# A change to a kernel

A Trainium2 kernel in raw Bass. Each change is traced through the code before it is run; then its result is given, and at the end why.

## The inputs

From the reference program:

~~~python
kernel_name = 'mk_gnn_ffn_d1_gnn_r8_e8e657'
~~~

The reference program's inputs, by name, type and shape:

~~~text
x: float32 [1250, 768]
src: int32 [40000]
dst: int32 [40000]
L0_gnn_W1: float32 [768, 1024]
L0_gnn_a_src1: float32 [4, 256]
L0_gnn_a_dst1: float32 [4, 256]
L0_gnn_b1: float32 [1024]
L0_gnn_g1: float32 [1024]
L0_gnn_be1: float32 [1024]
L0_gnn_Wr1: float32 [768, 1024]
L0_gnn_br1: float32 [1024]
L0_gnn_W2: float32 [1024, 768]
L0_gnn_a_src2: float32 [1, 768]
L0_gnn_a_dst2: float32 [1, 768]
L0_gnn_b2: float32 [768]
L0_gnn_g2: float32 [768]
L0_gnn_be2: float32 [768]
L0_gnn_Wr2: float32 [1024, 768]
L0_gnn_br2: float32 [768]
L0_ffn_Wqk: float32 [768, 1536]
L0_ffn_bqk: float32 [1536]
L0_ffn_Wv: float32 [3, 768, 256]
L0_ffn_bv: float32 [3, 256]
L0_ffn_conv_w: float32 [256, 1, 3]
L0_ffn_conv_b: float32 [256]
L0_ffn_glob: float32 [4, 256]
L0_ffn_pos_bias: float32 [64, 64]
L0_ffn_Wg1: float32 [768, 32]
L0_ffn_bg1: float32 [32]
L0_ffn_Wg2: float32 [32, 3]
L0_ffn_bg2: float32 [3]
L0_ffn_Wp: float32 [768, 768]
L0_ffn_bp: float32 [768]
~~~

## The kernel

This version passes the check below. Parts that the changes do not touch are left out, as marked.

~~~python
import concourse.bass as bass
from concourse import mybir
from contextlib import ExitStack
FP32 = mybir.dt.float32
FP32R = mybir.dt.float32r
FP16 = mybir.dt.float16
BF16 = mybir.dt.bfloat16
I32 = mybir.dt.int32
U16 = mybir.dt.uint16
ALU = mybir.AluOpType
ACT = mybir.ActivationFunctionType
AX = mybir.AxisListType
NODES, C_IN = 1250, 768
P = 128
NB = 10
NPAD = NB * P
KT = C_IN // P
# ... lines 18 to 26 left out
EXPERTS, HD = 3, 256
GATE = 32
LN_EPS = 1e-5
SLOPE = 0.2
ABSENT = -1.0e30
BANK = 512
class Chain:
    def __init__(self, eng, sem, links=0, turn=0):
        self.eng, self.sem, self.links, self.turn, self.n = eng, sem, links, turn, 0
    def __call__(self, instruction):
        instruction.then_inc(self.sem, 1)
        self.n += 1
        self.eng.wait_ge(self.sem, self.turn * self.links + self.n)
    def end(self):
        assert self.n == self.links, self.n
def scope(nc, ctx):
    sems = []
    def clear():
        if sems:
            with nc.Block() as block:
                @block.gpsimd
                def _(pool):
                    nc.clear_and_free_semaphores(sems)
    ctx.callback(clear)
    def sb(name, shape, dt):
        return ctx.enter_context(nc.sbuf_tensor(name, shape, dt))
    def ps(name, shape, dt=FP32):
        return ctx.enter_context(nc.psum_tensor(name, shape, dt))
    def sem(name):
        sems.append(nc.alloc_semaphore(name))
        return sems[-1]
    return sb, ps, sem
def blocks_by_two(eng):
    with eng.Fori(0, NB // 2) as turn:
        for u in (0, 1):
            yield turn * 2 + u, u, turn
def x_loads(b, u):
    return (b - u) * 8 + 16
def one_ahead(eng, early, late, done=0, peel=False):
    if not done:
        early(0, 0)
    if peel:
        for b in (0, 1):
            early(b + 1, 1 - b)
            late(b, b)
    with eng.Fori(1 if peel else 0, NB // 2 - 1) as turn:
        early(turn * 2 + 1, 1)
        late(turn * 2, 0)
        early(turn * 2 + 2, 0)
        late(turn * 2 + 1, 1)
    early(NB - 1, 1)
    late(NB - 2, 0)
    late(NB - 1, 1)
class PartedWeight:
# ... lines 81 to 113 stand in the diff
        src_i, dst_i = sb("src_i", [P, CHUNKS], I32), sb("dst_i", [P, CHUNKS], I32)
        src_f, dst_f = sb("src_f", [P, CHUNKS], FP32), sb("dst_f", [P, CHUNKS], FP32)
        block_i, block_f = sb("block_i", [P, CHUNKS], I32), sb("block_f", [P, CHUNKS], BF16)
        span, span_all = sb("span", [P, 2, GROUPS], FP32), sb("span_all", [P, 2, GROUPS], FP32)
        block_ids = sb("block_ids", [1, NB, GROUPS], BF16)
        upward, downward = sb("upward", [1, NB, GROUPS], BF16), sb("downward", [1, NB, GROUPS], BF16)
        above, member = sb("above", [1, NB, GROUPS], BF16), sb("member", [1, NB, GROUPS], BF16)
        node_ids = sb("node_ids", [P, NPAD], FP16)
        row = sb("row", [1, 4, NB], FP32)
        table = sb("table", [1, NB], I32)
        shifted = sb("shifted", [P, NPAD + (NB - 1) * P], BF16)
        AT = (NB - 1) * P
        src_hot = sb("src_hot", [P, SLOTS, GROUP, NPAD], BF16)
        dst_hot = sb("dst_hot", [P, SLOTS, GROUP, P], BF16)
        minus_dst, one = sb("minus_dst", [P, CHUNKS], FP32), sb("one", [P, 1], FP32)
        distance = sb("distance", [P, SLOTS, GROUP, P], BF16)
        count_t = [sb(f"count_t{u}", [P, NPAD], U16) for u in (0, 1)]
        raw_w = [sb(f"raw_w{u}", [P, w.shape[1]], FP32)[:, :] for u in (0, 1)]
        parted = PartedWeight(sem, "weight", w, raw_w, w_parts, w.shape[0] // P)
        sums = [ps(f"sums{u}", [P, 3 * BANK]) for u in (0, 1)]
        stored = [sem(f"stored{u}") for u in (0, 1)]
        edges_in, consts, ids_ready = sem("edges_in"), sem("consts"), sem("ids_ready")
        span_ready, span_reduced, table_ready = sem("span_ready"), sem("span_reduced"), sem("table_ready")
        hot_ready, slots_free = sem("hot_ready"), sem("slots_free")
        distance_ready, dst_ready, minus_ready = sem("distance_ready"), sem("dst_ready"), sem("minus_ready")
        sums_free, order = sem("sums_free"), sem("order0")
        block = ctx.enter_context(nc.Block())
        def bounds(eng, b):
            entry = eng.value_load(table[0:1, bass.ds(b, 1)], min_val=0, max_val=NB * GROUPS * DIGIT ** 2 - 1)
            return [nc.s_assert_within(eng.snap(digit), 0, most,
                                       skip_runtime_bounds_check_because="the table is made of such digits")
                    for digit, most in ((entry % DIGIT, GROUPS - 1), (entry // DIGIT % DIGIT, GROUPS),
                                        (entry // DIGIT ** 2, GROUPS * (NB - 1)))]
        def group_of(eng, first, i):
            return bass.ds(nc.s_assert_within(
                eng.snap(first + i), 0, GROUPS - 1,
                skip_runtime_bounds_check_because="the table's ends lie within the groups"), 1)
        def by_group(t):
            return t[:, :].rearrange("p (g c) -> p g c", c=GROUP)
        @block.sync
        def _(sp):
            sp.dma_start(src_i[:, :], src).then_inc(edges_in, 16)
            sp.dma_start(dst_i[:, :], dst).then_inc(edges_in, 16)
            parted.load(sp)
            for u in (0, 1):
                sp.sem_inc(stored[u], 16)
            for b, u, _ in blocks_by_two(sp):
                sp.wait_ge(sums_free, b + 3)
                sp.dma_start(counts[bass.ds(b, 1), :, :].rearrange("b p s -> (b p) s"), count_t[u][:, :]
                             ).then_inc(stored[u], 16)
            for u in (0, 1):
                sp.wait_ge(stored[u], 16 * (NB // 2 + 1))
        @block.gpsimd
        def _(pool):
# ... lines 168 to 185 left out
            parted.low(pool)
        @block.vector
        def _(dve):
# ... lines 189 to 205 left out
            for i, number in enumerate((upward, downward)):
# ... lines 207 to 222 left out
            with dve.Fori(0, NB) as b:
                first, groups, before = bounds(dve, b)
                with dve.Fori(0, groups) as i:
# ... lines 226 to 240 left out
        def _(pe):
# ... lines 242 to 244 left out
            for b, u, _ in blocks_by_two(pe):
# ... lines 246 to 252 left out
                with pe.Fori(0, groups) as i:
# ... lines 254 to 264 left out
        def _(act):
            act.sem_inc(sums_free, 2)
            parted.high(act)
# ... lines 268 to 270 left out
            def destinations(b, u):
                first, groups, before = bounds(act, b)
                with act.Fori(0, groups) as i:
# ... lines 274 to 276 left out
                    act.wait_ge(slots_free, turn + 1)
                    for j in range(GROUP - 1):
                        last = act.activation(
                            distance[:, slot, j, :], node_ids[:, bass.ds(b * P, P)].unsqueeze(1),
                            ACT.Square, bias=by_group(minus_dst)[:, group, j])
                    last.then_inc(distance_ready, 1)
                    act.wait_ge(distance_ready, turn + 1)
                    act.activation(dst_hot[:, slot, 0:GROUP - 1, :], distance[:, slot, 0:GROUP - 1, :],
                                   ACT.Relu, bias=one[:, :], scale=-1.0).then_inc(dst_ready, 1)
                return before, before + groups
            def take(b, u, groups_done):
                act.wait_ge(slots_free, groups_done + SLOTS)
                act.wait_ge(stored[u], x_loads(b, u))
                act.activation(count_t[u][:, :], sums[u][:, 0:NPAD], ACT.Copy).then_inc(sums_free, 1)
            destinations(0, 0)
            with act.Fori(0, NB // 2 - 1) as turn:
                for u in (0, 1):
                    before, _ = destinations(turn * 2 + u + 1, 1 - u)
                    take(turn * 2 + u, u, before)
            before, after = destinations(NB - 1, 1)
            take(NB - 2, 0, before)
            take(NB - 1, 1, after)
def split_wait(eng, passed):
    eng.sem_inc(passed, 1)
def normalize(nc, dve, pool_sems, link, value, stats, out, width):
    stats_ready, root_ready, passed, count = pool_sems
    parts = width // 2 if width // 2 <= BANK else BANK
    n = width // parts
    for i in range(n):
        link(dve.bn_stats(stats[:, 8 + 6 * i:14 + 6 * i], value[:, i * parts:(i + 1) * parts]))
    split_wait(dve, passed)
    dve.bn_aggr(stats[:, 0:2], stats[:, 8:8 + 6 * n]).then_inc(stats_ready, 1)
    dve.wait_ge(root_ready, count)
    return dve.tensor_scalar(out, value, stats[:, 0:1], stats[:, 3:4], ALU.subtract, ALU.mult)
def root(nc, pool, stats, eps_half, chain):
    chain(pool.tensor_tensor(stats[:, 2:3], stats[:, 1:2], eps_half[:, 0:1], ALU.add))
    return pool.tensor_tensor(stats[:, 3:4], stats[:, 2:3], eps_half[:, 1:2], ALU.pow)
def split_products(a, b):
    if len(a) == 1:
        return [(a[0], b[0])]
    return [(a[0], b[0]), (a[0], b[1]), (a[1], b[0])]
def project(nc, kt, heads, width, normalized, x, residual, weights, skips, w_skip, b_skip, a_src, a_dst, ident,
            ones, eps_half, xl, src_row, dst_col, skip):
    F, C = heads * width, kt * P
    PARTS = [(n, min(BANK, F - n)) for n in range(0, F, BANK)]
    with ExitStack() as ctx:
        sb, ps, sem = scope(nc, ctx)
        L = f"_p{heads}"
        skip_bias = sb("skip_bias" + L, [P, F], FP32)
        att = sb("att" + L, [P, 2, F], FP32)
        xt = [sb(f"xt{L}{u}", [P, C], FP32) for u in (0, 1)]
        xT = [[sb(f"xT{part}{L}{u}", [P, kt, P], FP32R) for part in (0, 1)] for u in (0, 1)]
        stats = [sb(f"stats{L}{u}", [P, 24], FP32) for u in (0, 1)]
        terms = [sb(f"terms{L}{u}", [P, 2 * heads], FP32) for u in (0, 1)]
# ... lines 331 to 337 stand in the diff
        ps_a = ps("ps_a" + L, [P, BANK])
        (rows_in, x_free, stats_ready, root_ready, pool_order, xn_ready, turned, high_moved, xT_moved,
         product, product_free, low_kept, skipped, skip_free, terms_done, diag_ready, row_ready, row_free,
         biased, order, passed) = (
            sem(n + L) for n in (
                "rows_in", "x_free", "stats_ready", "root_ready", "pool_order", "xn_ready", "turned",
                "high_moved", "xT_moved", "product", "product_free", "low_kept", "skipped", "skip_free",
                "terms_done", "diag_ready", "row_ready", "row_free", "biased", "order", "passed"))
        x_in, res_in, skip_out = ([sem(f"{n}{L}{u}") for u in (0, 1)] for n in ("x_in", "res_in", "skip_out"))
        block = ctx.enter_context(nc.Block())
        def rows_of(dram, b):
            return dram[bass.ds(b, 1), :, :].rearrange("b p c -> (b p) c")
        @block.sync
        def _(sp):
            def load_rows(b, u):
                sp.wait_ge(x_free, b + 1)
                sp.dma_start(xt[u][:, :], rows_of(x, b)).then_inc(x_in[u], 16)
            for b in (0, 1):
                load_rows(b, b)
            parted.load(sp)
            with sp.Fori(1, NB // 2) as turn:
                for u in (0, 1):
                    load_rows(turn * 2 + u, u)
# ... lines 361 to 366 stand in the diff
                for b, u, _ in blocks_by_two(pool):
                    chain = Chain(pool, pool_order, 1, b)
                    pool.wait_ge(stats_ready, b + 1)
# ... lines 370 to 376 stand in the diff
                    pool.wait_ge(res_in[u], x_loads(b, u))
                    pool.tensor_tensor(out[u][:, :], out[u][:, :], skip_bias[:, :], ALU.add).then_inc(biased, 1)
        @block.vector
        def _(dve):
            if normalized:
                dve.sem_inc(x_free, 2)
            def norm(b, u):
                if normalized:
                    link = Chain(dve, order, 2, b)
                    dve.wait_ge(x_in[u], x_loads(b, u))
                    normalize(nc, dve, (stats_ready, root_ready, passed, b + 1), link, xt[u][:, :], stats[u],
                              xt[u][:, :], C).then_inc(xn_ready, 1)
                    link.end()
            def low_part(b, u):
                dve.wait_ge(high_moved, b + 1)
                dve.tensor_tensor(xT[u][1][:, :, :], ps_t[:, 0:C].rearrange("p (k c) -> p k c", k=kt),
                                  xT[u][0][:, :, :], ALU.subtract).then_inc(xT_moved, 1)
            def finish(b, u):
                dve.wait_ge(product, b + 1)
                for h in range(heads):
                    for i in (0, 1):
                        last = dve.tensor_tensor_reduce(
                            out=unused[:, i, h, :], in0=ps_w[:, h * width:(h + 1) * width],
                            in1=att[:, i, h * width:(h + 1) * width], scale=1.0, scalar=0.0, op0=ALU.mult,
                            op1=ALU.add, accum_out=terms[u][:, i * heads + h:i * heads + h + 1])
                last.then_inc(terms_done, 1)
                dve.wait_ge(terms_done, b + 1)
                dve.tensor_copy(dst_col[:, bass.ds(b, 1), :], terms[u][:, heads:2 * heads].unsqueeze(1))
                for h in range(heads):
                    last = dve.tensor_scalar(diag[u][:, h, :], ident[:, :], terms[u][:, h:h + 1], None, ALU.mult)
                last.then_inc(diag_ready, 1)
                if len(xl) == 2:
                    dve.wait_ge(low_kept, b + 1)
                    dve.tensor_tensor(xl[1][:, bass.ds(b, 1), :], ps_w[:, 0:F].unsqueeze(1),
                                      xl[0][:, bass.ds(b, 1), :], ALU.subtract).then_inc(product_free, 1)
                dve.wait_ge(skipped, b + 1)
                if residual is None:
                    dve.wait_ge(skip_out[u], x_loads(b, u))
                    dve.tensor_tensor(out[u][:, :], ps_s[:, 0:F], skip_bias[:, :], ALU.add).then_inc(skip_free, 1)
                else:
                    dve.wait_ge(biased, b + 1)
                    dve.tensor_tensor(out[u][:, :], ps_s[:, 0:F], out[u][:, :], ALU.add).then_inc(skip_free, 1)
            norm(0, 0)
            norm(1, 1)
            low_part(0, 0)
            parted.low(dve)
            dve.wait_ge(rows_in, 48)
            with dve.Fori(0, NB // 2 - 1) as turn:
                for u in (0, 1):
                    b = turn * 2 + u
                    low_part(b + 1, 1 - u)
                    norm(b + 2, u)
                    finish(b, u)
            low_part(NB - 1, 1)
            finish(NB - 2, 0)
            finish(NB - 1, 1)
        @block.scalar
        def _(act):
            act.sem_inc(xT_moved, 1)
            act.sem_inc(product_free, 1)
            act.sem_inc(skip_free, 1)
            act.sem_inc(row_free, 1)
            def move_xT(b, u):
                act.wait_ge(turned, b + 3)
                act.activation(xT[u][0][:, :, :], ps_t[:, 0:C].rearrange("p (k c) -> p k c", k=kt), ACT.Copy).then_inc(high_moved, 1)
            def keep(b, u):
                act.wait_ge(terms_done, b + 1)
                act.activation(xl[0][:, bass.ds(b, 1), :], ps_w[:, 0:F].unsqueeze(1), ACT.Copy
                               ).then_inc(product_free if len(xl) == 1 else low_kept, 1)
                act.wait_ge(row_ready, b + 1)
                act.activation(src_row[:, :, bass.ds(b * P, P)], ps_a[:, 0:heads * P].rearrange("p (h c) -> p h c", h=heads),
                               ACT.Copy).then_inc(row_free, 1)
                act.wait_ge(skip_free, b + 2)
                act.dma_start(rows_of(skip, b), out[u][:, :]).then_inc(skip_out[u], 16)
            move_xT(0, 0)
            parted.high(act)
            for u in (0, 1):
                act.sem_inc(skip_out[u], 16)
            one_ahead(act, move_xT, keep, done=1)
            for u in (0, 1):
                act.wait_ge(skip_out[u], 16 * (NB // 2 + 1))
        @block.tensor
        def _(pe):
            pe.sem_inc(turned, 2)
            def transposes(b, u):
                if normalized:
                    pe.wait_ge(xn_ready, b + 1)
                else:
                    pe.wait_ge(x_in[u], x_loads(b, u))
                pe.wait_ge(xT_moved, b + 1)
                for k in range(kt):
                    last = pe.transpose(ps_t[:, k * P:(k + 1) * P], xt[u][:, k * P:(k + 1) * P], ident[:, :])
                last.then_inc(turned, 1)
                pe.wait_ge(turned, b + 3)
                pe.sem_inc(x_free, 1)
            def products(b, u):
                pe.wait_ge(xT_moved, b + 2)
                for to, of, free, done in ((ps_w, weights, product_free, product), (ps_s, skips, skip_free, skipped)):
                    pe.wait_ge(free, b + 1)
                    if of is skips and isinstance(b, int) and b == 0:
                        parted.wait(pe)
                    pairs = split_products(xT[u], of)
                    for n, wide in PARTS:
                        for k in range(kt):
                            for i, (left, right) in enumerate(pairs):
                                last = pe.matmul(to[:, n:n + wide], left[:, k, :], right[:, k, n:n + wide],
                                                 start=(k == 0 and i == 0), stop=(k == kt - 1 and i == len(pairs) - 1))
                    last.then_inc(done, 1)
                pe.wait_ge(diag_ready, b + 1)
                pe.wait_ge(row_free, b + 1)
                pe.matmul(ps_a[:, 0:heads * P], ones[:, :], diag[u][:, :, :].rearrange("p h c -> p (h c)"),
                          start=True, stop=True).then_inc(row_ready, 1)
            if not normalized:
                pe.sem_inc(x_free, 2)
            one_ahead(pe, transposes, products, peel=True)
def attend(nc, heads, width, relu, counts, xl, src_row, dst_col, bias, gain, shift, eps_half, ident, skip, out,
           next_weight=None, next_parts=None):
    UNITS = 2 * heads
    F = heads * width
    BANKS = -(-F // BANK)
    PER_UNIT = -(-width // BANK)
    PER_BANK = max(1, BANK // width)
    SPLIT = len(xl) == 2
    def staged(eng, steps):
        longest = max(lag for lag, _ in steps)
        def tick(turn, j, first=-longest, end=UNITS):
            for lag, step in steps:
                k = j - lag
                if first <= k < end:
                    step(turn * 2 + k // heads, k % heads, turn * UNITS + k, k % UNITS)
        peeled = -(-longest // UNITS)
        for turn in range(peeled):
            for j in range(UNITS):
                tick(turn, j, first=-turn * UNITS)
        with eng.Fori(peeled, NB // 2) as turn:
# ... lines 512 to 521 left out
    with ExitStack() as ctx:
        sb, ps, sem = scope(nc, ctx)
        L = f"_{heads}"
        rows = sb("rows" + L, [P, 3, F], FP32)
        bias_row, gain_row, shift_row = (rows[:, i, :] for i in range(3))
        edge_t = [sb(f"edge_t{L}{u}", [P, NPAD], U16) for u in (0, 1)]
        absent = sb("absent" + L, [P, NPAD], FP32)
        present = [sb(f"present{L}{u}", [P, NPAD], FP32) for u in (0, 1)]
        steep = [sb(f"steep{L}{u}", [P, NPAD], FP32) for u in (0, 1)]
        flat = [sb(f"flat{L}{u}", [P, NPAD], FP32) for u in (0, 1)]
        weight = [sb(f"weight{L}{u}", [P, NPAD], FP32) for u in (0, 1)]
        weight_T = [[sb(f"weight_T{part}{L}{u}", [P, NB, P], FP32R if SPLIT else FP32)
                     for part in range(len(xl))] for u in (0, 1)]
        cols = [sb(f"cols{L}{u}", [P, 5], FP32) for u in (0, 1)]
        total, inverse = sb("total" + L, [P, UNITS], FP32), sb("inverse" + L, [P, UNITS], FP32)
        h = [sb(f"h{L}{u}", [P, F], FP32) for u in (0, 1)]
        skip_t = [sb(f"skip_t{L}{u}", [P, F], FP32) for u in (0, 1)]
        stats = [sb(f"stats{L}{u}", [P, 24], FP32) for u in (0, 1)]
        ps_t = [ps(f"ps_t{L}{u}", [P, 3 * BANK]) for u in (0, 1)]
        ps_o = ps("ps_o" + L, [P, 2 * BANK])
        (rows_in, absent_ready, present_ready, order_max, max_ready, steep_ready, flat_ready, larger_ready,
         weight_ready, order_total, inverse_ready, turned, high_ready, T_ready, summed, sums_free, biased,
         order_stats, passed, stats_ready, pool_order, root_ready, scaled_out, gained, shifted_out, h_free,
         h_ready) = (
            sem(n + L) for n in (
                "rows_in", "absent_ready", "present_ready", "order_max", "max_ready", "steep_ready",
                "flat_ready", "larger_ready", "weight_ready", "order_total", "inverse_ready", "turned",
                "high_ready", "T_ready", "summed", "sums_free", "biased", "order_stats", "passed",
                "stats_ready", "pool_order", "root_ready", "scaled_out", "gained", "shifted_out", "h_free",
                "h_ready"))
        skip_in = [sem(f"skip_in{L}{u}") for u in (0, 1)]
        h_out = [sem(f"h_out{L}{u}") for u in (0, 1)]
        edges_in = [sem(f"edges_in{L}{u}") for u in (0, 1)]
        parted = None
        if next_weight is not None:
            assert next_weight.shape[0] // P == NB - 2
            raw_w = [sb(f"raw_next{u}", [P, next_weight.shape[1]], FP32)[:, :] for u in (0, 1)]
            parted = PartedWeight(sem, "next_weight", next_weight, raw_w, next_parts, NB - 2)
        block = ctx.enter_context(nc.Block())
        @block.sync
        def _(sp):
# ... lines 563 to 569 left out
            for i, r in enumerate((bias, gain, shift)):
                sp.dma_start(rows[:, i, :], r.partition_broadcast(P)).then_inc(rows_in, 16)
            if parted:
                sp.sem_inc(parted.split, 2)
            with sp.Fori(1, NB // 2) as turn:
                for u in (0, 1):
# ... lines 576 to 579 left out
                    if parted:
                        parted.load_tile(sp, b - 2, u)
# ... lines 582 to 584 left out
        def _(pool):
            pool.wait_ge(rows_in, 48)
            def finish(b, u, then_bias):
                if not relu:
                    chain = Chain(pool, pool_order, 1, b)
                    pool.wait_ge(stats_ready, b + 1)
                    root(nc, pool, stats[u], eps_half, chain).then_inc(root_ready, 1)
                    chain.end()
                    pool.wait_ge(skip_in[u], x_loads(b, u))
# ... lines 594 to 596 left out
                chain = Chain(pool, pool_order, 3, b)
                pool.wait_ge(stats_ready, b + 1)
# ... lines 599 to 601 left out
                pool.tensor_tensor(stats[u][:, 5:6], stats[u][:, 4:5], eps_half[:, 2:3], ALU.mult).then_inc(root_ready, 1)
# ... lines 603 to 611 left out
            with pool.Fori(0, NB // 2 - 1) as turn:
                for u in (0, 1):
                    b = turn * 2 + u
                    finish(b, u, lambda: add_bias(b + 1, 1 - u))
                    if parted:
                        parted.low_tile(pool, b, u)
# ... lines 618 to 620 left out
        def _(dve):
# ... lines 622 to 624 left out
            def largest(b, head, unit, j):
                u, bu, c = j % 2, j // heads % 2, cols[j % 2]
                if head == 0:
                    dve.wait_ge(edges_in[bu], x_loads(b, bu))
# ... lines 629 to 654 left out
            def weigh(b, head, unit, j):
                u = j % 2
                dve.wait_ge(turned, unit + 1)
# ... lines 658 to 676 left out
            def statistics(b, head, unit, j):
                if head != heads - 1:
                    return
                bu = j // heads % 2
                dve.wait_ge(biased, b + 1)
                part = F // BANKS
                for i in range(BANKS):
                    last = dve.bn_stats(stats[bu][:, 8 + 6 * i:14 + 6 * i], h[bu][:, i * part:(i + 1) * part])
                last.then_inc(order_stats, 1)
                dve.wait_ge(order_stats, b + 1)
                split_wait(dve, passed)
                dve.bn_aggr(stats[bu][:, 0:2], stats[bu][:, 8:8 + 6 * BANKS]).then_inc(stats_ready, 1)
            def close(b, head, unit, j):
                if head != heads - 1:
                    return
                bu = j // heads % 2
                dve.wait_ge(shifted_out, b + 1)
                if relu:
                    dve.wait_ge(skip_in[bu], x_loads(b, bu))
                    last = dve.scalar_tensor_tensor(out=h[bu][:, :], in0=h[bu][:, :], scalar=0.0, in1=skip_t[bu][:, :],
                                                    op0=ALU.max, op1=ALU.add)
                else:
                    dve.wait_ge(gained, b + 1)
                    last = dve.scalar_tensor_tensor(out=h[bu][:, :], in0=h[bu][:, :], scalar=stats[bu][:, 3:4],
                                                    in1=skip_t[bu][:, :], op0=ALU.mult, op1=ALU.add)
                last.then_inc(h_ready, 1)
                dve.wait_ge(h_ready, b + 1)
                dve.sem_inc(h_free, 1)
            def gain_up(b, head, unit, j):
                dve.wait_ge(rows_in, 48)
                dve.wait_ge(root_ready, b + 1)
                bu = j // heads % 2
                dve.scalar_tensor_tensor(out=h[bu][:, :], in0=h[bu][:, :], scalar=stats[bu][:, 0:1],
                                         in1=gain_row, op0=ALU.subtract, op1=ALU.mult).then_inc(gained, 1)
            if relu:
                staged(dve, [(1, biases), (2, larger), (0, largest), (2, weigh), (0, minus_sum), (7, close),
                             (2, invert), (5, statistics), (0, minus_leaky)])
            else:
                staged(dve, ([(2, low_part)] if SPLIT else []) + [
                    (0, largest), (1, larger), (0, minus_sum), (0, minus_leaky), (0, biases), (1, weigh), (4, gain_up), (2, invert), (4, close),
                    (3, statistics)])
        @block.scalar
        def _(act):
            act.sem_inc(T_ready, 2)
            act.sem_inc(sums_free, BANKS)
            for u in (0, 1):
                act.sem_inc(h_out[u], 16)
            act.sem_inc(weight_ready, 2)
            def exponentials(b, head, unit, j):
                u = j % 2
                act.wait_ge(max_ready, unit + 1)
                act.activation(steep[u][:, :], present[u][:, :], ACT.Exp, bias=cols[u][:, 3:4]).then_inc(steep_ready, 1)
                act.wait_ge(weight_ready, unit + 1)
# ... lines 730 to 736 stand in the diff
                act.wait_ge(turned, unit + 3)
                act.activation(weight_T[u][0][:, :, :], ps_t[u][:, 0:NPAD].rearrange("p (s d) -> p s d", d=P),
                               ACT.Copy).then_inc(high_ready if SPLIT else T_ready, 1)
            def take(b, head, unit, j):
                bu = j // heads % 2
                for i, bank in enumerate(banks_done(head)):
                    act.wait_ge(summed, unit * PER_UNIT + 2 * PER_UNIT + i + 1)
                    if i == 0:
                        act.wait_ge(inverse_ready, b * (heads // min(PER_BANK, heads)) + head // PER_BANK + 1)
                    if bank == 0:
                        act.wait_ge(h_out[bu], x_loads(b, bu))
                    at, end = bank * BANK, min(F, bank * BANK + BANK)
                    for n in range(at, end, min(width, end - at)):
                        wide = min(width, end - at)
                        unit_at = j - head + n // width
                        last = act.activation(h[bu][:, n:n + wide], ps_o[:, n:n + wide], ACT.Identity,
                                              scale=inverse[:, unit_at:unit_at + 1])
                    last.then_inc(sums_free, 1)
            def store(b, head, unit, j):
                if head != heads - 1:
                    return
                bu = j // heads % 2
                act.wait_ge(h_ready, b + 1)
                act.dma_start(rows_of(out, b), h[bu][:, :]).then_inc(h_out[bu], 16)
            def scale(b, head, unit, j):
                if head != heads - 1:
                    return
                bu = j // heads % 2
                act.wait_ge(root_ready, b + 1)
                act.activation(h[bu][:, :], h[bu][:, :], ACT.Identity, scale=stats[bu][:, 3:4],
                               bias=stats[bu][:, 5:6]).then_inc(scaled_out, 1)
            if heads == 1:
                staged(act, [(0, exponentials), (1, move_T), (4, store), (2, take)])
            else:
                staged(act, [(3, move_T), (6, scale), (1, exponentials), (4, take), (7, store),
                             (0, high_weight)])
            for u in (0, 1):
                act.wait_ge(h_out[u], 16 * (NB // 2 + 1))
        @block.tensor
        def _(pe):
            pe.sem_inc(turned, 2)
            pe.sem_inc(summed, 2 * PER_UNIT)
            def turn_weights(b, head, unit, j):
                u = j % 2
                pe.wait_ge(weight_ready, unit + 3)
                pe.wait_ge(T_ready, unit + 1)
                for s in range(NB):
                    last = pe.transpose(ps_t[u][:, s * P:(s + 1) * P], weight[u][:, s * P:(s + 1) * P], ident[:, :])
                last.then_inc(turned, 1)
            def sum_up(b, head, unit, j):
                u = j % 2
                pe.wait_ge(T_ready, unit + 3)
                for i, n in enumerate(range(0, width, BANK)):
# ... lines 790 to 794 left out
                    for s in range(NB):
                        for k, (of, to) in enumerate(pairs):
# ... lines 797 to 801 left out
class ThirdsOfWeights:
    def __init__(self, sem, name, buffers, parts):
        self.buffers, self.parts = buffers, parts
        self.loaded = [sem(f"{name}_loaded{u}") for u in (0, 1)]
        self.high_done, self.split = sem(name + "_high_done"), sem(name + "_split")
    def start(self, sp):
        sp.sem_inc(self.split, 2)
    def load(self, sp, turn, sources):
        for g in range(3):
            sp.wait_ge(self.split, turn * 3 + (2, 1, 3)[g])
            sp.dma_start(self.buffers[g % 2], sources[g]).then_inc(self.loaded[g % 2], 16)
    def high(self, act, turn, g):
        act.wait_ge(self.loaded[g % 2], 16 * (turn + 1 if g == 1 else turn * 2 + 1 + g // 2))
        act.activation(self.parts[0][:, g, :, :], self.buffers[g % 2], ACT.Copy).then_inc(self.high_done, 1)
    def low(self, pool, turn):
        for g in range(3):
            pool.wait_ge(self.high_done, turn * 3 + g + 1)
            pool.tensor_tensor(self.parts[1][:, g, :, :], self.buffers[g % 2], self.parts[0][:, g, :, :],
                               ALU.subtract).then_inc(self.split, 1)
    def wait(self, eng, turn):
        eng.wait_ge(self.split, turn * 3 + 5)
# ... lines 823 to 827 left out
def turn_tokens(nc, x, xt, ident, eps_half, xnT, wqk, wv, w_parts, buffers, w1, b1, w2, b2, logits):
    with ExitStack() as ctx:
        sb, ps, sem = scope(nc, ctx)
# ... lines 831 to 840 left out
        (stats_ready, mean_scaled, root_ready, pool_order, xn_ready, turned, high_moved, moved, order,
         cleared, gates_in, gate_high, gate_split, hidden_done, hidden_ready, logits_done) = (
            sem(n + "_n") for n in (
                "stats_ready", "mean_scaled", "root_ready", "pool_order", "xn_ready", "turned", "high_moved",
# ... lines 845 to 847 left out
        thirds = ThirdsOfWeights(sem, "first", buffers, w_parts)
# ... lines 849 to 856 left out
        def _(pool):
# ... lines 858 to 862 left out
            pool.dma_start(gate_b2[:, 0, :], b2.partition_broadcast(P)).then_inc(gates_in, 16)
            for b in range(NB):
                chain = Chain(pool, pool_order, 2, b)
                pool.wait_ge(stats_ready, b + 1)
# ... lines 867 to 870 left out
                pool.tensor_tensor(stats[:, b, 5:6], stats[:, b, 4:5], eps_half[:, 2:3], ALU.mult).then_inc(root_ready, 1)
            thirds.low(pool, 0)
        @block.vector
        def _(dve):
            def statistics(b):
# ... lines 876 to 880 left out
                dve.bn_aggr(stats[:, b, 0:2], stats[:, b, 8:20]).then_inc(stats_ready, 1)
            def low_part(b):
                dve.wait_ge(high_moved, b + 1)
# ... lines 884 to 899 left out
        def _(pe):
            pe.sem_inc(turned, 2)
            def transposes(b):
                pe.wait_ge(xn_ready, b + 1)
# ... lines 904 to 906 left out
                last.then_inc(turned, 1)
            def gate_hidden(first, end):
                pe.wait_ge(moved, end + 2)
                pairs = split_products(gate_parts, xnT)
                for k in range(KT):
                    for i, (left, right) in enumerate(pairs):
# ... lines 913 to 933 left out
        def _(act):
            act.sem_inc(moved, 2)
            def shift(b):
                act.wait_ge(root_ready, b + 1)
                act.activation(xt[:, b, :], xt[:, b, :], ACT.Identity, scale=stats[:, b, 3:4],
                               bias=stats[:, b, 5:6]).then_inc(xn_ready, 1)
            def high_part(b):
                act.wait_ge(turned, b + 3)
                act.activation(xnT[0][:, :, b * P:(b + 1) * P], ps_t[b % 2][:, 0:C_IN].rearrange("p (k c) -> p k c", k=KT),
                               ACT.Copy).then_inc(high_moved, 1)
# ... lines 944 to 959 left out
def choose_experts(dve, gate, gate_exp, scratch, shifted, exp_ready, link, share):
# ... lines 961 to 970 left out
    for i, (x, y, op) in enumerate(((g[1], g[0], ALU.is_gt), (g[2], g[0], ALU.is_gt),
# ... lines 972 to 984 left out
def run_experts(nc, xnT, wqk, bqk, wv, bv, conv_w, conv_b, w_out, w, buffers, gate, share, ident, y):
# ... lines 986 to 989 left out
    with ExitStack() as ctx:
        sb, ps, sem = scope(nc, ctx)
# ... lines 992 to 1008 left out
        thirds = ThirdsOfWeights(sem, "next", buffers, w)
        (loaded, consts, projected, a_free, b_free, y_free, q_raw, q_tap, order, tap_order, q_ready, k_ready, v_ready,
         scored, masked, max_ready, prob_ready, turned, summed, taken, values_done, v_free, v_projected) = (
            sem(n + "_x") for n in (
                "loaded", "consts", "projected", "a_free", "b_free", "y_free", "q_raw", "q_tap",
                "order", "tap_order", "q_ready", "k_ready", "v_ready", "scored", "masked", "max_ready", "prob_ready",
                "turned", "summed", "taken", "values_done", "v_free", "v_projected"))
        block = ctx.enter_context(nc.Block())
        @block.sync
        def _(sp):
            sp.dma_start(qk_bias[:, :, :, :], bqk.rearrange("(g e c p) -> p g e c", g=2, e=EXPERTS, c=CT, p=P),
                         allow_slow_non_contiguous=True).then_inc(loaded, 16)
            sp.dma_start(v_bias[:, :, :].rearrange("p e c -> p (e c)"), bv.rearrange("e c -> (e c)").partition_broadcast(P)).then_inc(loaded, 16)
            sp.dma_start(taps[:, 0, :, :], conv_w.rearrange("(c p) o t -> p c (o t)", p=P)).then_inc(loaded, 16)
            sp.dma_start(tap_bias[:, 0, :], conv_b.rearrange("(c p) -> p c", p=P),
                         allow_slow_non_contiguous=True).then_inc(loaded, 16)
            thirds.start(sp)
            with sp.Fori(0, EXPERTS - 1) as e:
# ... lines 1027 to 1029 left out
        def _(pool):
# ... lines 1031 to 1041 left out
            with pool.Fori(0, EXPERTS) as e:
                thirds.low(pool, e)
        @block.tensor
        def _(pe):
            pe.sem_inc(y_free, 1)
            pe.sem_inc(v_free, 1)
            with pe.Fori(0, EXPERTS) as e:
                pe.wait_ge(thirds.split, e * 3 + 2)
                for i in range(2 * CT):
# ... lines 1051 to 1056 left out
                    for n in range(0, NPAD, BANK):
                        wide = min(BANK, NPAD - n)
                        for k in range(KT):
                            for j, (left, right) in enumerate(split_products(w, xnT)):
# ... lines 1061 to 1064 left out
                def value(b):
                    pe.wait_ge(v_free, e * NB + b + 1)
                    for k in range(KT):
                        for j, (left, right) in enumerate(split_products(xnT, w)):
# ... lines 1069 to 1082 left out
                def turn(i):
# ... lines 1084 to 1087 left out
                    last.then_inc(turned, 1)
# ... lines 1089 to 1112 left out
        def _(act):
# ... lines 1114 to 1118 left out
            act.wait_ge(loaded, 64)
            act.wait_ge(consts, 2)
            with act.Fori(0, EXPERTS) as e:
# ... lines 1122 to 1135 left out
                for i in range(NB):
# ... lines 1137 to 1142 left out
                    act.wait_ge(turned, e * NB + i + 1)
# ... lines 1144 to 1150 left out
        def _(dve):
            choose_experts(dve, gate, gate_exp, scratch, gate_shifted, gate_exp_ready, Chain(dve, gate_order), share)
            dve.wait_ge(loaded, 64)
            dve.wait_ge(consts, 2)
            with dve.Fori(0, EXPERTS) as e:
# ... lines 1156 to 1204 left out
def project_out(nc, y, w, bias, x, ident, out):
    with ExitStack() as ctx:
        sb, ps, sem = scope(nc, ctx)
# ... lines 1208 to 1213 left out
        loaded, y_ready, turned, high_moved, moved, product, taken, out_ready = (
            sem(n + "_o") for n in ("loaded", "y_ready", "turned", "high_moved", "moved", "product", "taken",
# ... lines 1216 to 1221 left out
        def _(sp):
            sp.dma_start(bias_row[:, :], bias.partition_broadcast(P)).then_inc(loaded, 16)
# ... lines 1224 to 1229 left out
        def _(pool):
            for b, u, _ in blocks_by_two(pool):
                pool.wait_ge(turned, b + 1)
                pool.tensor_copy(yt[u][:, :], y[:, bass.ds(b, 1), :].rearrange("p b c -> p (b c)")).then_inc(y_ready, 1)
        @block.tensor
        def _(pe):
            pe.sem_inc(turned, 2)
            def transposes(b, u):
# ... lines 1238 to 1241 left out
                last.then_inc(turned, 1)
            def products(b, u):
                pe.wait_ge(moved, b + 2)
                pe.wait_ge(taken, b + 1)
                for g in range(3):
                    for k in range(KT):
                        for i, (left, right) in enumerate(split_products(yT[u], w)):
# ... lines 1249 to 1253 left out
        def _(act):
            act.sem_inc(moved, 1)
            act.sem_inc(product, 2)
            def move_yT(b, u):
                act.wait_ge(turned, b + 3)
                act.wait_ge(product, b + 1)
                act.activation(yT[u][0][:, :, :], ps_t[:, 0:C_IN].rearrange("p (k c) -> p k c", k=KT), ACT.Copy).then_inc(high_moved, 1)
# ... lines 1261 to 1267 left out
        def _(dve):
            dve.sem_inc(taken, 2)
            dve.sem_inc(out_ready, 2)
            dve.wait_ge(loaded, 16)
            def low_part(b, u):
                dve.wait_ge(high_moved, b + 1)
                dve.tensor_tensor(yT[u][1][:, :, :], ps_t[:, 0:C_IN].rearrange("p (k c) -> p k c", k=KT),
                                  yT[u][0][:, :, :], ALU.subtract).then_inc(moved, 1)
            def close(b, u):
                dve.wait_ge(stored[u], x_loads(b, u))
# ... lines 1278 to 1280 left out
                dve.wait_ge(x_in[u], x_loads(b, u))
                dve.tensor_tensor(out_t[u][:, :], out_t[u][:, :], xt[u][:, :], ALU.add).then_inc(out_ready, 1)
            one_ahead(dve, low_part, close)
def gnn_then_experts(nc, x, src, dst, W1, a_src1, a_dst1, b1, g1, be1, Wr1, br1, W2, a_src2, a_dst2, b2, g2, be2,
# ... lines 1285 to 1290 left out
    with ExitStack() as ctx:
        sb, _, sem = scope(nc, ctx)
# ... lines 1293 to 1306 left out
        with ExitStack() as graph:
            g_sb, _, _ = scope(nc, graph)
            shared = [g_sb(f"weight_{part}", [P, KT * HC], FP32R) for part in ("high", "low")]
            for (layer, kt, heads, width, feats, residual, w, a_src, a_dst, bias, gain, shift, w_skip, b_skip, skip,
# ... lines 1311 to 1313 left out
                F = heads * width
                weights = [t[:, :].rearrange("p (k n) -> p k n", k=kt) for t in shared]
                with ExitStack() as one:
# ... lines 1317 to 1323 left out
                    with ExitStack() as skip_weights:
                        s_sb, _, _ = scope(nc, skip_weights)
                        skips = [s_sb(f"skips{layer}_{part}", [P, kt, F], FP32R) for part in ("high", "low")]
                        project(nc, kt, heads, width, layer == 1, feats, residual, weights, skips, w_skip, b_skip,
                                a_src, a_dst, ident, ones, eps_half, xl, src_row, dst_col, skip)
# ... lines 1329 to 1336 left out
        with ExitStack() as experts:
            e_sb, _, _ = scope(nc, experts)
            buffers = [e_sb(f"w_raw{u}", [P, KT, HD], FP32)[:, :, :] for u in (0, 1)]
            turn_tokens(nc, x2, y, ident, eps_half, xnT, Wqk, Wv, w_parts, buffers, Wg1, bg1, Wg2, bg2, gate)
            run_experts(nc, xnT, Wqk, bqk, Wv, bv, conv_w, conv_b, Wp, w_parts, buffers, gate, share, ident, y)
# ... lines 1342 to 1365 left out
~~~

## The check

Each version is built for the chip and then run in the instruction-level simulator with its race detector on. The run must end, and the outputs must be finite and agree with the reference within bounds. A version can fail by a data race, a semaphore race, a deadlock, NaN or inf, wrong values, a read of memory that it has not written, or a refusal by the build. The simulator fills memory that was never written with NaN and refuses most reads of bytes that still belong to an earlier tile.

## Change 1, to the kernel above

~~~diff
--- before.py
+++ after.py
@@ -81,33 +81,34 @@
     def __init__(self, sem, name, w, buffers, parts, kt):
         self.tiles = w.rearrange("(k p) n -> k p n", p=P)
         self.buffers, self.parts, self.kt = buffers, parts, kt
-        self.loaded = [sem(f"{name}_loaded{u}") for u in (0, 1)]
+        self.loaded = [sem(f"{name}_loaded{u}") for u in range(len(buffers))]
         self.high_done, self.split = sem(name + "_high_done"), sem(name + "_split")
     def each(self, eng, step):
-        with eng.Fori(0, self.kt // 2) as turn:
-            for u in (0, 1):
-                step(eng, turn * 2 + u, u)
-    def load_tile(self, eng, k, u):
+        slots = len(self.buffers)
+        with eng.Fori(0, self.kt // slots) as turn:
+            for u in range(slots):
+                step(eng, turn * slots + u, u, turn * 16 + 16)
+    def load_tile(self, eng, k, u, loads=None):
         eng.wait_ge(self.split, k + 1)
         eng.dma_start(self.buffers[u], self.tiles[bass.ds(k, 1), :, :].rearrange("k p n -> (k p) n")
                       ).then_inc(self.loaded[u], 16)
-    def high_tile(self, act, k, u):
-        act.wait_ge(self.loaded[u], x_loads(k, u))
+    def high_tile(self, act, k, u, loads):
+        act.wait_ge(self.loaded[u], loads)
         act.activation(self.parts[0][:, bass.ds(k, 1), :], self.buffers[u].unsqueeze(1), ACT.Copy
                        ).then_inc(self.high_done, 1)
-    def low_tile(self, eng, k, u):
+    def low_tile(self, eng, k, u, loads=None):
         eng.wait_ge(self.high_done, k + 1)
         eng.tensor_tensor(self.parts[1][:, bass.ds(k, 1), :], self.buffers[u].unsqueeze(1),
                           self.parts[0][:, bass.ds(k, 1), :], ALU.subtract).then_inc(self.split, 1)
     def load(self, eng):
-        eng.sem_inc(self.split, 2)
+        eng.sem_inc(self.split, len(self.buffers))
         self.each(eng, self.load_tile)
     def high(self, act):
         self.each(act, self.high_tile)
     def low(self, eng):
         self.each(eng, self.low_tile)
     def wait(self, pe):
-        pe.wait_ge(self.split, self.kt + 2)
+        pe.wait_ge(self.split, self.kt + len(self.buffers))
 def count_edges(nc, src, dst, counts, w, w_parts):
     with ExitStack() as ctx:
         sb, ps, sem = scope(nc, ctx)
@@ -331,7 +332,8 @@
         diag = [sb(f"diag{L}{u}", [P, heads, P], FP32) for u in (0, 1)]
         unused = sb("unused" + L, [P, 2, heads, width], BF16)
         out = [sb(f"out{L}{u}", [P, F], FP32) for u in (0, 1)]
-        parted = PartedWeight(sem, "skips" + L, w_skip, [t[:, :] for t in out], skips, kt)
+        stages = [out[0][:, :], out[1][:, :], att[:, 0, :], att[:, 1, :]][:4 if kt % 4 == 0 else 3]
+        parted = PartedWeight(sem, "skips" + L, w_skip, stages, skips, kt)
         ps_t = ps("ps_t" + L, [P, 2 * BANK])
         ps_w = ps("ps_w" + L, [P, 2 * BANK])
         ps_s = ps("ps_s" + L, [P, 2 * BANK])
@@ -361,6 +363,7 @@
         @block.gpsimd
         def _(pool):
             pool.dma_start(skip_bias[:, :], b_skip.partition_broadcast(P)).then_inc(rows_in, 16)
+            parted.wait(pool)
             for i, a in enumerate((a_src, a_dst)):
                 pool.dma_start(att[:, i, :], a.rearrange("h c -> (h c)").partition_broadcast(P)).then_inc(rows_in, 16)
             if normalized:
@@ -370,7 +373,6 @@
                     root(nc, pool, stats[u], eps_half, chain).then_inc(root_ready, 1)
                     chain.end()
             if residual is not None:
-                parted.wait(pool)
                 for b, u, _ in blocks_by_two(pool):
                     pool.wait_ge(skip_out[u], x_loads(b, u))
                     pool.dma_start(out[u][:, :], rows_of(residual, b)).then_inc(res_in[u], 16)
@@ -730,7 +732,7 @@
                 act.activation(flat[u][:, :], present[u][:, :], ACT.Exp, bias=cols[u][:, 4:5], scale=SLOPE).then_inc(flat_ready, 1)
             def high_weight(b, head, unit, j):
                 if parted and head == 1 and not isinstance(b, int):
-                    parted.high_tile(act, b - 2, j // heads % 2)
+                    parted.high_tile(act, b - 2, j // heads % 2, x_loads(b - 2, j // heads % 2))
             def move_T(b, head, unit, j):
                 u = j % 2
                 act.wait_ge(summed, unit * PER_UNIT + PER_UNIT)
~~~

### Trace

1. The hunks, in the diff's order.
- `PartedWeight.__init__`: one `loaded` semaphore per buffer instead of two.
- `each`: `kt // slots` turns of `slots` tiles, passing a load count `turn * 16 + 16`.
- `load_tile`, `high_tile`, `low_tile`: take `loads`; `high_tile` waits on it.
- `load`, `wait`: the constant 2 becomes `len(self.buffers)`.
- `project`: `stages` is `out[0]`, `out[1]`, `att[:, 0, :]` and, when `kt % 4 == 0`, `att[:, 1, :]`.
- `project`, gpsimd: `parted.wait(pool)` is now before the `att` DMAs, so ahead of `if normalized:`; the copy under `residual is not None` is removed.
- `attend`: `high_weight` passes `x_loads(b - 2, ...)`.

2. Is the ring arithmetic right for the unchanged two-buffer users? In `count_edges`, `kt` is `w.shape[0] // P`. With two buffers the old count was `x_loads(k, u) = (k - u) * 8 + 16`; for k = 2·turn + u this is 16·turn + 16, the new `turn * 16 + 16`. Turn 0 waits for 16, turn 1 for 32. In `attend`, `load_tile(sp, b - 2, u)` and `low_tile(pool, b, u)` use the default `loads=None`, and `high_tile` gets the same number it formerly computed. `sp.sem_inc(parted.split, 2)` there matches its two buffers. These agree.

3. Does a three-slot ring reuse a buffer too early? For kt = 6, `slots` is 3 and there are 2 turns. `load` adds 3 to `split`. Tiles 0, 1, 2 wait for 1, 2, 3, all met by that increment. Tile 3 goes into slot 0 and waits for `split >= 4`, met only when `low_tile` of tile 0 has completed; that subtraction itself follows `high_done >= 1`. Tile 5 waits for 6, that is, low of tile 2. The last `low` brings `split` to 9, and `wait` asks for 6 + 3 = 9. For kt = 8 there are 4 slots, 2 turns, and a final 12 = 8 + 4. No tile is left over in either case.

4. Are the stage operands well formed? `att` is `[P, 2, F]` FP32, so `att[:, 0, :]` is `[P, F]`, as `out[0][:, :]` is; `unsqueeze(1)` gives `[P, 1, F]` for both. All are SBUF FP32, read by ScalarE and VectorE and written by DMA. No SBUF tensor is added, and only one or two semaphores per `project`.

5. Can the `a_src` and `a_dst` loads overwrite a staged tile? These DMAs are issued by `pool` after `parted.wait(pool)`, whose value is reached only when every `low_tile` has completed, hence after all reads of the stages. The first reader of `att` as attention rows is `finish`, after `dve.wait_ge(rows_in, 48)`, and 48 counts all three DMAs. So the bytes are protected. `dve.wait_ge(rows_in, 48)` comes after `parted.low(dve)`, so that wait by itself does not hold up the staging.

6. Does the removed wait leave `out` unprotected when there is a residual? The gpsimd queue still passes `parted.wait(pool)` earlier in its program, before the residual DMA into `out[u]`. The order is kept. Without a residual, VectorE's own `finish` writes `out` after `skipped`, which follows the PE's `parted.wait(pe)`.

7. Can `parted.wait(pool)` be reached and passed where it now stands? The gpsimd program is: the `skip_bias` DMA, `parted.wait(pool)`, two `att` DMAs, then `if normalized:` the loop with `pool.wait_ge(stats_ready, b + 1)` and `root(...).then_inc(root_ready, 1)`. Engines follow their own programs, so no `root` can be issued until `split` is full.

8. What fills `split` on the normalized call? `project` is called with `layer == 1` for `normalized`; in the layer where this holds, `dve` runs `dve.sem_inc(x_free, 2)`, `norm(0, 0)`, `norm(1, 1)`, `low_part(0, 0)`, and only then `parted.low(dve)`. `norm(0, 0)` waits for `x_in[0] >= 16`, which `sp` supplies through `load_rows(0, 0)`, since `x_free` is 2. It issues `bn_stats`, then `bn_aggr(...).then_inc(stats_ready, 1)`, and in `normalize` stops at `dve.wait_ge(root_ready, count)` with count = 0 + 1 = 1.

9. Who else could raise `root_ready`? In `project` the only increment is the one in the gpsimd loop. No priming `sem_inc(root_ready, ...)` occurs on any of the five engines, whose programs are all printed for this function. Therefore `root_ready` is 0 while `pool` stands at `parted.wait(pool)`.

10. Could the splits come about without VectorE passing `norm`? `split` starts at 0 and `sp` adds 3 or 4 in `parted.load(sp)`. All other increments come from `low_tile`, called by `parted.low(dve)`, which is behind `norm(0, 0)`. So `split` stays at `slots`, against a demand of `kt + slots`. With kt = 6 that is 3 against 9; with kt = 8 it is 4 against 12. ScalarE is stuck as well: `move_xT(0, 0)` needs `turned >= 3`, the PE primes 2, and its `transposes(0, 0)` waits for `xn_ready >= 1`, the increment on the last instruction of `normalize`. So `parted.high(act)` does not start either.

11. The cycle closes: `pool` at `split` waits on VectorE's lows; VectorE at `root_ready` waits on `pool`. It does not depend on timing. In the version before the change the wait stood after the normalization loop, under `residual is not None`, so `pool` served all ten `root` steps first.

12. Does the other layer have it? Without `normalized`, `norm` returns at once, `pe.sem_inc(x_free, 2)` releases the loads, transposes run from `x_in`, `move_xT(0, 0)` and `low_part(0, 0)` pass, and the lows follow. That call would complete; it does not help the normalized one.

13. The ring, the counts and the `att` overwrite are ordered; nothing printed points to a build refusal over operands. The one fault is the certain wait cycle between `parted.wait(pool)` and `dve.wait_ge(root_ready, count)` in the normalized `project`. The forecast is a deadlock, met at block 0 of that layer on every schedule.

Verdict before the run: it deadlocks (chance of passing: 2 in 100).

### Result

The version deadlocked.

~~~text
DeadlockException: Deadlock detected!
simulate(): machine quiescent with 9 timeline(s) still parked — deadlock:
  Core 0: PL waits for DVE, DVE waits for PL.
  The program has branches, so an instruction said to be still to come may never run.
  Core 0: PL is stuck at I-1346 (DMACopy, kernel.py:368): skips_p4_split (Sem105) is 3 and must be >= 9. DVE I-1402 (TensorTensor, kernel.py:101) would add 1, but comes 11 instructions after I-1380, where DVE is stuck; 2 more instructions would add to it.
  Core 0: DVE is stuck at I-1380 (TensorScalarPtr, kernel.py:311): root_ready_p4 (Sem109) is 0 and must be >= 1. PL I-1360 (TensorTensor, kernel.py:314) would add 1, but comes 6 instructions after I-1346, where PL is stuck; 1 more instruction would add to it.
  Core 0: ACT is stuck at I-1590 (Activation, kernel.py:443): turned_p4 (Sem112) is 2 and must be >= 3. PE I-1727 (Matmult, kernel.py:470) would add 1, but comes 6 instructions after I-1721, where PE is stuck; 5 more instructions would add to it.
  Core 0: SP is stuck at I-8234 (FusedRegOps, just before kernel.py:93): skips_p4_split (Sem105) is 3 and must be >= 4. DVE I-1402 (TensorTensor, kernel.py:101) would add 1, but comes 11 instructions after I-1380, where DVE is stuck; 2 more instructions would add to it.
  Core 0: PE is stuck at I-1721 (EventSemaphore, just
~~~

## Trying a fix

Step 11 found this cycle: PL holds at `skips_p4_split` 3 of 9, DVE at `root_ready_p4` 0 of 1. The `att` loads need an engine that owes no roots, yet must precede DVE's `rows_in` wait: `sp`, after `parted.load(sp)`. The residual wait returns to `pool`.

~~~diff
--- before.py
+++ after.py
@@ -358,4 +358,7 @@
                 load_rows(b, b)
             parted.load(sp)
+            parted.wait(sp)
+            for i, a in enumerate((a_src, a_dst)):
+                sp.dma_start(att[:, i, :], a.rearrange("h c -> (h c)").partition_broadcast(P)).then_inc(rows_in, 16)
             with sp.Fori(1, NB // 2) as turn:
                 for u in (0, 1):
@@ -364,7 +367,4 @@
         def _(pool):
             pool.dma_start(skip_bias[:, :], b_skip.partition_broadcast(P)).then_inc(rows_in, 16)
-            parted.wait(pool)
-            for i, a in enumerate((a_src, a_dst)):
-                pool.dma_start(att[:, i, :], a.rearrange("h c -> (h c)").partition_broadcast(P)).then_inc(rows_in, 16)
             if normalized:
                 for b, u, _ in blocks_by_two(pool):
@@ -374,4 +374,5 @@
                     chain.end()
             if residual is not None:
+                parted.wait(pool)
                 for b, u, _ in blocks_by_two(pool):
                     pool.wait_ge(skip_out[u], x_loads(b, u))
~~~

`pool` reaches the roots at once, so the norms and lows proceed. `sp` waits only after blocks 0 and 1 and every staged tile are issued, so `split` can fill; then `rows_in` reaches 48 and VectorE enters its loop. Rows 2 onward are issued later but nothing before the lows needs them. The remaining risk is a fault in the three- or four-slot ring that the deadlock hid. Chance of passing: 88 in 100.

The patched version stopped with an error in the simulator.

~~~text
RuntimeError: Attempt to update semaphore #106 rows_in_p4 but it's being used by a software dma
~~~

### A second try, on top of the first

The run shows that the first try's patch fell short: it stopped with an error over `rows_in_p4`. The message says that semaphore #106, `rows_in_p4`, is in use by a software DMA when something else tries to update it. `pool` issues the `skip_bias` load, a software DMA adding 16 to `rows_in`. The patch moved the two `att` loads to `sp`, a hardware queue, and left `.then_inc(rows_in, 16)` on them, so one semaphore had both kinds of updater. The `att` loads need a semaphore of their own: `att_in`, to 32, with `rows_in` now ending at 16. VectorE must wait for both before `finish`. Moving `skip_bias` to `sp` would also unify the updaters, but it would take that load off the queue of the `pool` code that adds it.

~~~diff
--- before.py
+++ after.py
@@ -347,4 +347,5 @@
                 "terms_done", "diag_ready", "row_ready", "row_free", "biased", "order", "passed"))
         x_in, res_in, skip_out = ([sem(f"{n}{L}{u}") for u in (0, 1)] for n in ("x_in", "res_in", "skip_out"))
+        att_in = sem("att_in" + L)
         block = ctx.enter_context(nc.Block())
         def rows_of(dram, b):
@@ -360,5 +361,5 @@
             parted.wait(sp)
             for i, a in enumerate((a_src, a_dst)):
-                sp.dma_start(att[:, i, :], a.rearrange("h c -> (h c)").partition_broadcast(P)).then_inc(rows_in, 16)
+                sp.dma_start(att[:, i, :], a.rearrange("h c -> (h c)").partition_broadcast(P)).then_inc(att_in, 16)
             with sp.Fori(1, NB // 2) as turn:
                 for u in (0, 1):
@@ -424,5 +425,6 @@
             low_part(0, 0)
             parted.low(dve)
-            dve.wait_ge(rows_in, 48)
+            dve.wait_ge(rows_in, 16)
+            dve.wait_ge(att_in, 32)
             with dve.Fori(0, NB // 2 - 1) as turn:
                 for u in (0, 1):
~~~

Each of the two semaphores now has one kind of updater: `rows_in` gets 16 from `pool` and `att_in` gets 32 from `sp`. VectorE's two waits cover all three loads before `finish`. `sp` issues the `att` loads once `split` is full, which needs no step behind those waits, so no cycle returns. One semaphore more per `project` is the small added cost; a fault hidden in the ring or the residual path is the remaining risk. Chance of passing: 87 in 100.

The patched version passed the check.

The run confirms the wait cycle is gone and accepts separate semaphores; the patched version was not run on a chip. The patch cures the fault and keeps the wider ring. It adds an order: `sp` issues rows 2 onward only after every low. No run tested the restored residual wait alone. The first try asked too much in saying that the `att` loads need an engine that owes no roots. The lows need only the roots of `norm(0, 0)` and `norm(1, 1)`, so Pool could wait for `split` and issue those loads between its second and third roots; that was not tried. Pool's printed residual loop adds `skip_bias` without a wait on `rows_in`, as it did before the change; `pool.wait_ge(rows_in, 16)` there would state that the load comes before the add.

## Why change 1 failed

The rule is that an engine does not pass an unmet semaphore wait. Before the change Pool served every root first, and the `att` loads needed no wait because `att` held no staged tile. The first try's run adds a rule of the simulator: a semaphore in use by a software DMA takes no update from a hardware one. A chip would hang on the cycle too; the Trainium skill, on debugging hangs, lists unsatisfiable semaphore waits as a usual cause.

The trace in hindsight. Steps 7 to 11 decided it and hold: Pool needs the lows, VectorE needs `root_ready`. The message places the cycle in the `_p4` call. The `kt` 8 figures of steps 3 and 10 rest on call lines left out, though `next_weight.shape[0] // P == NB - 2` makes 8 likely. Step 12's claim for the other layer was not run on the failing version; the patched version ran to the end. The runs showed no second fault in the change; the semaphore error came from the first try.

To carry over. When a wait is added to one engine's program or moved earlier in it, list every increment that follows it there and check whether the engines that must satisfy the wait first need one of those increments, directly or through another engine.
